# A change to a kernel

A Trainium2 kernel in raw Bass. Each change is traced through the code before it is run; then its result is given, and at the end why.

## The inputs

The reference program's inputs, by name, type and shape:

~~~text
x: float32 [1250, 1024]
src: int32 [20000]
dst: int32 [20000]
L0_gnn_W: float32 [1024, 1024]
L0_gnn_a: float32 [1, 2048]
L0_mix_w_query_left: float32 [1024, 1024]
L0_mix_w_query_right: float32 [1024, 1024]
L0_mix_w_key: float32 [1024, 1024]
L0_mix_w_value: float32 [1024, 1024]
L0_ffn_gate_W: float32 [1024, 8]
L0_ffn_gate_b: float32 [8]
L0_ffn_expert_W: float32 [8, 1024, 1024]
L0_ffn_expert_b: float32 [8, 1024]
~~~

## The kernel

This version passes the check below. Parts that the changes do not touch are left out, as marked.

~~~python
from contextlib import ExitStack
import concourse.bass as bass
from concourse import mybir
def gps_layer(nc, x, src, dst, gnn_W, gnn_a, w_ql, w_qr, w_key, w_value, gate_W, gate_b, expert_W, expert_b, out):
    f32, f32r = mybir.dt.float32, mybir.dt.float32r
    f16, bf16 = mybir.dt.float16, mybir.dt.bfloat16
    i32, i16, u8 = mybir.dt.int32, mybir.dt.int16, mybir.dt.uint8
    ALU, ACT, AX = mybir.AluOpType, mybir.ActivationFunctionType, mybir.AxisListType
    P = 128
    N, D = x.shape
    E = src.shape[0]
    NE = expert_b.shape[0]
    NT = (N + P - 1) // P
    KB = D // P
    HALF = 512
    NH = D // HALF
    MB = HALF // P
    ROWS = [min(P, N - t * P) for t in range(NT)]
    EP = 125
    EC = E // EP
    EH = EC // 2
    assert EP * EC == E
    NB = 7
    MERGE_Q = 9
    NTAB = 2
    CHC = 20
    NCH = EC // CHC
    TILE_CELLS = P * NT * P
    CELLS = NT * TILE_CELLS
    LATER = 1024.0
    assert EC % CHC == 0 and CHC % NTAB == 0 and EP < LATER and CELLS + P < 2 ** 24
# ... lines 32 to 38 stand in the diff
        lo = 0 if not QC else QC[-1][0] + QC[-1][1]
        QC.append((lo, ((N - lo) // (3 - c) + 1) // 2 * 2))
    QW = max(w for _, w in QC)
    assert sum(w for _, w in QC) == N and N % 2 == 0
    base = (nc.sbuf_base + 31) // 32 * 32
    RING, BIG, ACC, RAW, QT, SMALL = 0, 16384, 36864, 47104, 49152, 52224
    ctx = ExitStack()
    with ctx:
        def at(name, word, shape, dt=f32):
            return nc.alloc_sbuf_tensor_at(name, shape, dt, offset=base + 4 * word)
        small_at = [SMALL]
        def small(name, shape, dt=f32):
            words = 1
            for s in shape[1:]:
                words *= s
            if dt == f16:
                words = (words + 1) // 2
            t = at(name, small_at[0], shape, dt)
            small_at[0] += (words + 7) // 8 * 8
            assert base + 4 * small_at[0] <= nc.sbuf_usable_end
            return t
        def sem(name):
            return ctx.enter_context(nc.semaphore(name))
        w_hi = [at(f"w_hi{s}", RING + 8192 * s, [P, KB, HALF], f32r) for s in range(2)]
        w_lo = [at(f"w_lo{s}", RING + 8192 * s + 4096, [P, KB, HALF], f32r) for s in range(2)]
        kv_in = [at(f"kv_in{s}", RING + 8192 * s + 4096, [P, KB, HALF]) for s in range(2)]
        w_raw = at("w_raw", RAW, [P, 2, 2, HALF])
# ... lines 66 to 80 left out
        t_hi = at("t_hi", T0, [P, KB, HALF], f32r)
        t_lo = at("t_lo", T0 + 4096, [P, KB, HALF], f32r)
        kv_out = at("kv_out", T0 + 8192, [P, 4, HALF])
        xt_hi = at("xt_hi", BIG, [P, KB, N], f32r)
        xt_lo = at("xt_lo", BIG + KB * N, [P, KB, N], f32r)
        A = ACC
# ... lines 87 to 89 left out
        X = A + 6144
        qs = at("qs", X, [P, 3, QW])
        xm = at("xm", X + HALF, [P, 2, HALF])
# ... lines 93 to 95 left out
        assert X + 3 * HALF <= CNT and CNT + 2 * NT * P + 2 * P <= QT
        hs = at("hs", X, [P, 4, HALF])
        a_bc = at("a_bc", QT, [P, 2 * D])
        a_junk = at("a_junk", QT + 2 * D, [P, HALF])
# ... lines 100 to 102 left out
        K0 = RING + 12288
        zeros = at("zeros", K0, [P, NT * P])
        src_i = at("src_i", K0 + 1280, [P, 2, EP], i32)
        dst_i = at("dst_i", K0 + 1536, [P, 2, EP], i32)
        src_t = at("src_t", K0 + 1792, [P, 2, EP], i32)
        dst_t = at("dst_t", K0 + 2048, [P, 2, EP], i32)
        key_r = at("key_r", K0 + 2304, [P, 2, P])
        key_t = at("key_t", K0 + 2560, [P, 2, EP])
        ROW_AT = [QT, BIG + 17408]
        rows = [at(f"rows{i}", ROW_AT[i], [P, CHC * EP]) for i in range(2)]
        same = [at(f"same{i}", QT + 2504 + 64 * i, [P, EP], bf16) for i in range(4)]
        key_c = at("key_c", QT + 2760, [P, EC])
        assert NT * P <= 1280 and 2 * P <= 256 and CHC * EP <= 2504 and EP <= 128 and 2760 + EC <= 3072
# ... lines 116 to 119 left out
        assert EP <= 880 and CHC <= 32 and ACC + 2 * NUP <= RAW - 1024
        ATT_N = NT * P
        att_at = [(X + 1536, A + 4096, A + 4096 + ATT_N), (RING, RING + ATT_N, RING + 2 * ATT_N)]
# ... lines 123 to 125 left out
        assert A + 4096 + 2 * ATT_N <= X + HALF and X + 1536 + ATT_N <= CNT
        R2 = RING + 3 * ATT_N
# ... lines 128 to 131 left out
        xg = at("xg", R2 + 9 * D, [P, 2, KB, P])
        R3 = R2 + 11 * D
        gw = at("gw", R3, [P, KB, NE])
        att_sum = at("att_sum", R3 + KB * NE, [P, 2, P])
        att_part = at("att_part", R3 + KB * NE + 2 * P, [P, NT // 2, P])
        assert NT == 10 and R3 + KB * NE + 2 * P + NT // 2 * P <= BIG
        e_hi = [at("e_hi0", BIG, [P, KB, D], f32r), at("e_hi1", RING, [P, KB, D], f32r)]
        NLO = 3
        LO_AT = [[BIG + 2 * KB * D + (k + MB) % KB * D for k in range(KB)], [BIG + KB * D + k * D for k in range(KB)],
# ... lines 141 to 146 stand in the diff
        lt_hi = at("lt_hi", EX + D, [P, KB, P], f32r)
        lt_lo = at("lt_lo", EX + 2 * D, [P, KB, P], f32r)
        y = at("y", EX + 3 * D, [P, D])
        NBIAS = 4
        assert EX + 6 * D <= RAW
        pad_r = at("pad_r", SMALL - HALF, [P, NE, P], f16)
        pad_c = at("pad_c", EX + 3 * D + HALF, [P, NE, NSLOT], f16)
        G = RAW
        def gate(name, shape, dt=f32):
            nonlocal G
            words = 1
            for d in shape[1:]:
                words *= d
            if dt in (f16, bf16):
                words = (words + 1) // 2
            t = at(name, G, shape, dt)
            G += (words + 7) // 8 * 8
            assert G <= SMALL - HALF
            return t
# ... lines 166 to 184 left out
        p_lo = gate("p_lo", [P, 2, NT], f16)
# ... lines 186 to 190 left out
        io16 = gate("io16", [P, P], f16)
        p_h16 = gate("p_h16", [P, 2, NT], f16)
        tokv16 = gate("tokv16", [P, NT], f16)
        io_mid = at("io_mid", EX, [P, P, NT], f16)
        io_slot = at("io_slot", EX + P * NT // 2, [P, NSLOT, 2 * NT], f16)
        assert P * NT // 2 + NSLOT * NT <= D
        YB = G
        tok_r = gate("tok_r", [P, 2, P, NT], f16)
        tok_c = gate("tok_c", [P, NSLOT, 2 * NT], f16)
        tok_s = gate("tok_s", [P, NSLOT, 2 * NT], bf16)
        tok_w = gate("tok_w", [P, 2 * NT, 3, NSLOT], bf16)
        w_part = gate("w_part", [P, 3, 2 * NT], bf16)
        w_rest = gate("w_rest", [P, 2 * NT])
        yb = at("yb", YB, [P, D])
# ... lines 205 to 211 stand in the diff
        ones = small("ones", [P, P])
        stats = small("stats", [P, 2, 6])
        mvx = small("mvx", [P, 2, 2])
        sdx = small("sdx", [P, 2])
        mv = small("mv", [P, 2])
        mean = small("mean", [P, NT])
        rstd = small("rstd", [P, NT])
        nt1 = small("nt1", [P, 1])
        nt2 = small("nt2", [P, 1])
        al = small("al", [P, NT])
        ar = small("ar", [P, NT])
        rsum = small("rsum", [P, NT])
        SH = small_at[0]
        small_at[0] += 2 * EC
        addr_i = at("addr_i", SH, [P, EC], i32)
# ... lines 227 to 234 left out
        pad_t = at("pad_t", SH + 88, [P, NE])
        out_seen = at("out_seen", SH + 104, [P, NE])
        al2 = small("al2", [P, NH, NT])
        ar2 = small("ar2", [P, NH, NT])
        gb = small("gb", [P, NE])
        w12 = small("w12", [P, 2 * NT])
        bounds = small("bounds", [P, NE + 1], i32)
# ... lines 242 to 249 stand in the diff
        ps = ctx.enter_context(nc.psum_tensor("ps", [P, 8, HALF], f32))
        kv_d = nc.dram_tensor("kv_d", (D, D), f32).ap()
        mix_d = nc.dram_tensor("mix_d", (N, D), f32).ap()
        xn2_d = nc.dram_tensor("xn2_d", (N, D), f32).ap()
        h_d = nc.dram_tensor("h_d", (N, D), f32).ap()
        q_d = nc.dram_tensor("q_d", (D, N), f32).ap()
        al_d = nc.dram_tensor("al_d", (NT * P, 1), f32).ap()
        cnt_d = [nc.dram_tensor(f"cnt_d{i}", (CELLS + P, 1), f32).ap() for i in range(NTAB)]
        key_d = nc.dram_tensor("key_d", (E, 1), f32).ap()
        def half(w, h):
            return w.rearrange("(k p) n -> p k n", p=P)[:, :, h * HALF:(h + 1) * HALF]
# ... lines 261 to 272 left out
        for m in range(KB):
            lo, width = m * P, D - m * P
            cut = [width] if width <= HALF else [HALF, width - HALF]
# ... lines 276 to 282 left out
        XN_PARTS = [[(0, HALF), (HALF, D)]] + [[(0, D)]] * (NT - 1)
# ... lines 284 to 297 left out
        assert sorted(XT_FIRST) == sorted((t, g) for t in XT_ORDER[:XT_AHEAD] for g in range(2))
# ... lines 299 to 313 left out
        phase("Q", [("act", "dve")[i % 2] for i, _ in Q_SEQ])
# ... lines 315 to 337 left out
        def q_job(i, c):
            return first["Q"] + Q_SEQ.index((i, c))
# ... lines 340 to 376 left out
        s_gate_used, s_gate, s_gexp = sem("s_gate_used"), sem("s_gate"), sem("s_gexp")
        s_tri2, s_gtot, s_gtotp, s_toks, s_tokp, s_route = (sem(n) for n in (
            "s_tri2", "s_gtot", "s_gtotp", "s_toks", "s_tokp", "s_route"))
        s_er = [[sem(f"s_er{b}_{k}") for k in range(0, KB, 2)] for b in range(NLO)]
        s_wtab, s_wsum, s_wslot = sem("s_wtab"), sem("s_wsum"), sem("s_wslot")
        s_bias = [sem(f"s_bias{b}") for b in range(NBIAS)]
        s_ehi, s_elo = sem("s_ehi"), sem("s_elo")
# ... lines 384 to 389 stand in the diff
        s_chain = sem("s_chain")
        s_pool = sem("s_pool")
        block = ctx.enter_context(nc.Block())
        ring_free = {2: first["T0"] + KB, 3: first["KV0"] + 4, 4: first["KV0"] + KB, 5: first["T1"] + KB,
                     6: first["KV1"] + 4, 7: first["KV1"] + KB}
        GNN_END = gnn_job[NT - 1] + 3
        FIRST_LO = 4
# ... lines 397 to 408 left out
        assert NCH * CH_JOBS == 3 * KB
        @block.sync
        def _(sp):
# ... lines 412 to 424 left out
            def load_rows(c):
                if c >= 2:
                    sp.wait_ge(s_pos, c - 1)
                sp.dma_start(rows[c % 2][:, :], key_d[c * CHC * EP:(c + 1) * CHC * EP, :].rearrange("n o -> o n").partition_broadcast(P)
                             ).then_inc(s_row[c % 2], 16)
            u = 0
            for _ in range(2):
# ... lines 432 to 442 left out
            for _ in range(2):
# ... lines 444 to 448 left out
            for _ in range(2):
# ... lines 450 to 456 left out
            for h in range(NH):
                for m in range(KB):
# ... lines 459 to 463 left out
                    for _ in range(LOADS[m]):
# ... lines 465 to 469 left out
                    sp.dma_start(kv_d[m * P:(m + 1) * P, h * HALF:(h + 1) * HALF], kv_out[:, m % 4]).then_inc(s_kvs[m % 4], 16)
                if h == 0:
                    for _ in range(UNITS):
# ... lines 473 to 484 left out
            for h in range(NH):
                for t in range(NT):
                    n, w = NT * h + t, ROWS[t]
                    sp.wait_ge(*released(h_job(h, t)))
                    sp.dma_start(h_d[t * P:t * P + w, h * HALF:(h + 1) * HALF], hs[0:w, n % 4, :]).then_inc(s_hst[n % 4], 16)
# ... lines 490 to 516 left out
            def load_residual(j):
# ... lines 518 to 520 left out
                sp.dma_start(xm[0:ROWS[t], j % 2, :], x[t * P:t * P + ROWS[t], h * HALF:(h + 1) * HALF]).then_inc(s_xr[j % 2], 16)
# ... lines 522 to 537 left out
            for t in range(NT):
# ... lines 539 to 543 left out
                for h in range(NH):
                    sp.wait_ge(*released(mix_job(t, h)))
                    j = NH * t + h
                    sp.dma_start(mix_d[t * P:t * P + ROWS[t], h * HALF:(h + 1) * HALF], xm[0:ROWS[t], j % 2, :]).then_inc(s_ms[j % 2], 16)
                    if 1 <= j and j + 1 < NH * NT:
                        load_residual(j + 1)
                if t + 3 < NT:
                    sp.wait_ge(s_full, mix_job(t, 1) + 1)
                    load_tile(t + 3)
# ... lines 553 to 563 stand in the diff
                sp.wait_ge(s_z, t - 1)
                sp.dma_start(al_bc[:, t % 2, :], al_d[t * P:(t + 1) * P, :].rearrange("p o -> o p").partition_broadcast(P)).then_inc(s_alb[t % 2], 16)
            load_target(2)
            for t in range(NT + 1):
                if t < NT:
                    if t >= 2:
                        sp.wait_ge(s_x2s[t % 2], 16 * (t // 2))
                    sp.dma_start(x_in[0:ROWS[t], t % 2, :], mix_d[t * P:t * P + ROWS[t], :]).then_inc(s_mx[t % 2], 16)
# ... lines 572 to 579 left out
                if t == 4:
                    sp.wait_ge(s_full, first["GNN"])
                    load_expert(0, range(MB))
                if t == NT:
                    sp.wait_ge(s_full, GNN_END)
                    load_expert(0, range(MB, KB))
                if t >= 1:
                    i = t - 1
                    sp.wait_ge(s_xn2, NT + i + 1)
                    sp.dma_start(xn2_d[i * P:i * P + ROWS[i], :], xn2[0:ROWS[i], i % 2, :]).then_inc(s_xn2d[i % 2], 16)
                    sp.dma_start(out[i * P:i * P + ROWS[i], :], x_in[0:ROWS[i], i % 2, :]).then_inc(s_x2s[i % 2], 16)
            load_bias(0)
            load_bias(1)
            load_expert(1, range(KB))
            sp.wait_ge(s_gate_used, NT)
            for i in range(2):
# ... lines 596 to 602 stand in the diff
            for e in range(2, NBIAS):
                load_bias(e)
            for e in range(1, NE - 2):
                sp.wait_ge(s_mm, first_block[e] * 3)
                load_expert(e + 2, range(KB), running=e)
                if e + NBIAS - 1 < NE:
                    sp.wait_ge(s_ye, first_block[e] * 2 + 2)
                    load_bias(e + NBIAS - 1)
            for h in range(NH):
                sp.wait_ge(s_sc[h], first_block[NE] * 16 + 16)
            sp.sem_inc(s_passed, 1)
# ... lines 614 to 616 left out
        def _(pool):
            nc.gpsimd.memset(ident[:, :], 0.0).then_inc(s_pool, 1)
            nc.gpsimd.memset(ones[:, :], 1.0).then_inc(s_const, 1)
            pool.wait_ge(s_pool, 1)
            nc.gpsimd.affine_select(out=ident[:, :], in_=ident[:, :], compare_op=ALU.not_equal, fill=1.0,
# ... lines 622 to 636 left out
            for j in range(EC):
# ... lines 638 to 642 left out
                nc.gpsimd.indirect_dma_start(out=cnt_d[i], out_offset=bass.IndirectOffsetOnAxis(ap=addr_i[:, j:j + 1], axis=0),
                                             in_=times[:, j:j + 1], in_offset=None, compute_op=ALU.add).then_inc(s_scat[i], 16)
# ... lines 645 to 667 left out
            for t in range(NT + 2):
# ... lines 669 to 673 left out
                if t == NT:
                    nc.gpsimd.iota(io_mid[:, :, :], [[1, P], [0, NT]], base=0, channel_multiplier=0,
                                   allow_small_or_imprecise_dtypes=True).then_inc(s_iom, 1)
                    nc.gpsimd.iota(io_slot[:, :, :], [[1, NSLOT], [0, 2 * NT]], base=0, channel_multiplier=0,
# ... lines 678 to 698 left out
            pool.wait_ge(s_gpos, 1)
            step(G.tensor_scalar(last_p[:, :], g_cum[:, :], -1.0, float(P), ALU.add, ALU.mult))
            G.tensor_scalar(last_b[:, :], g_cum[:, :], -1.0, None, ALU.add)
            step(G.tensor_tensor(pad_n[:, :], g_pos[:, 0, :], last_p[:, :], ALU.subtract))
            step(G.tensor_scalar(pad_n[:, :], pad_n[:, :], -MID, -1.0, ALU.is_ge, ALU.mult))
            step(G.tensor_tensor(pad_n[:, :], pad_n[:, :], g_mask[:, 0, :], ALU.mult))
            G.tensor_scalar(pad_n[:, :], pad_n[:, :], 1.0, None, ALU.add).then_inc(s_non, 1)
            pool.wait_ge(s_route, 1)
# ... lines 707 to 712 stand in the diff
            step(G.tensor_tensor(pad_at[:, :], pad_pre[:, :], pad_0[:, :], ALU.add))
            step(G.tensor_tensor(pad_at[:, :], pad_at[:, :], last_p[:, :], ALU.subtract))
            step(G.tensor_scalar(pad_ok[:, :], pad_at[:, :], float(P), None, ALU.is_lt))
            step(G.tensor_tensor(pad_ok[:, :], pad_ok[:, :], pad_n[:, :], ALU.mult))
# ... lines 717 to 723 stand in the diff
            for h in range(NH):
# ... lines 725 to 747 stand in the diff
            def split_hi(u):
                c, r = divmod(u, UNITS)
                act.wait_ge(s_raw[u % 2], 16 * (u // 2 + 1))
                if c >= 2 and r == 0 and c in ring_free:
                    act.wait_ge(s_full, ring_free[c])
                nc.scalar.copy(w_hi[c % 2][:, 2 * r:2 * r + 2, :], w_raw[:, u % 2]).then_inc(s_whi, 1)
            def evac(n, dst_ap, rows=P, cols=HALF):
                act.wait_ge(s_full, n + 1)
                i = nc.scalar.copy(dst_ap, ps[0:rows, n % NB, 0:cols])
# ... lines 757 to 763 left out
            for t in range(NT):
                act.wait_ge(s_var, t + 1)
                nc.scalar.activation(sdx[0:ROWS[t], t % 2:t % 2 + 1], mvx[0:ROWS[t], t % 2, 1:2], ACT.Sqrt).then_inc(s_sd, 1)
                for p, (lo, hi) in enumerate(XN_PARTS[t]):
                    act.wait_ge(s_xn, XN_COUNT[t] + p + 1)
                    nc.scalar.copy(xn_hi[0:ROWS[t], t, lo:hi], acc[0:ROWS[t], t, lo:hi]).then_inc(s_xhi, 1)
            u = 0
            for _ in range(2):
                split_hi(u)
                u += 1
            for i, (m, lo, w) in enumerate(G_PIECES):
                off = UPPER[m] + lo - m * P
                evac(first["G"] + i, gu_hi[:, off:off + w], cols=w)
                if i == NB - 1:
                    for _ in range(2):
# ... lines 779 to 782 left out
            for h in range(NH):
                for m in range(KB):
# ... lines 785 to 787 left out
                    for _ in range(splits("T", h, m)):
                        split_hi(u)
                        u += 1
                for m in range(KB):
                    for _ in range(splits("KV", h, m)):
                        split_hi(u)
                        u += 1
            def xt_high(parts):
                for t, g in parts:
# ... lines 797 to 799 left out
                    nc.scalar.copy(xt_hi[:, MB * g:MB * g + MB, t * P:t * P + w],
                                   ps[:, n % NB, :].rearrange("p (b c) -> p b c", c=P)[:, :, 0:w]).then_inc(s_hi, 1)
            xt_high(XT_FIRST)
            def q_hi_split(i):
                act.wait_ge(s_q[i % 3], 16 * (i // 3 + 1))
                w = P if i < NQ else ROWS[i - NQ]
                nc.scalar.copy(q_hi[i % 3][:, :, 0:w], q_in[i % 3][:, :, 0:w]).then_inc(s_qhi, 1)
            for h in range(NH):
                for t in range(NT):
# ... lines 809 to 812 left out
                    evac(h_job(h, t), hs[0:ROWS[t], n % 4, :], rows=ROWS[t])
# ... lines 814 to 823 left out
            for i in range(NQ):
                if 1 <= i and i + 2 < NQ:
                    q_hi_split(i + 2)
                if 1 <= i <= 2 * UNITS:
                    h, r = divmod(i - 1, UNITS)
                    act.wait_ge(s_kvu[i - 1], 16)
                    nc.scalar.copy(w_hi[h][:, 2 * r:2 * r + 2, :], kv_in[h][:, 2 * r:2 * r + 2, :]).then_inc(s_kvhi, 1)
# ... lines 831 to 836 left out
            def h_split(t):
                act.wait_ge(s_x[t], 48)
                nc.scalar.copy(h_hi[0:ROWS[t], t, :], h_in[0:ROWS[t], t, :]).then_inc(s_hhi, 1)
            for t in range(NT):
# ... lines 841 to 847 left out
                if t == NT - 1:
                    act.wait_ge(s_full, mix_job(NT - 3, 1) + 1)
                    act.wait_ge(s_att, 1)
                    nc.scalar.copy(att_hi[0][:, :, :], att[0][:, :, :]).then_inc(s_atthi, 1)
                    h_split(t)
            def nodes_out(i):
# ... lines 854 to 857 left out
                for h in range(NH):
                    n = gnn_half(i, h)
                    act.wait_ge(s_full, n + 1)
                    c = slice(h * HALF, (h + 1) * HALF)
# ... lines 862 to 864 left out
            def gate_in(i):
# ... lines 866 to 868 left out
                for g in range(2):
                    n = tr_job[i] + g
                    act.wait_ge(s_full, n + 1)
                    nc.scalar.copy(xg[:, i % 2, MB * g:MB * g + MB, 0:w],
                                   ps[:, n % NB, :].rearrange("p (b c) -> p b c", c=P)[:, :, 0:w]).then_inc(s_free_act, 1)
            for t in range(NT + 1):
                if 1 <= t < NT:
# ... lines 876 to 878 left out
                    nc.scalar.copy(att_hi[t % 2][:, :, :], att[t % 2][:, :, :]).then_inc(s_atthi, 1)
                if t >= 2:
                    nodes_out(t - 2)
                if t + 1 < NT:
                    act.wait_ge(s_z, t + 2)
                    v = att[(t + 1) % 2][:, :, :]
                    nc.scalar.activation(v, v, ACT.Exp, scale=-1.0).then_inc(s_e, 1)
                if t >= 4:
# ... lines 887 to 893 stand in the diff
                nc.scalar.copy(lt_hi[:, MB * g:MB * g + MB, :],
                               ps[:, 4 + g, :].rearrange("p (b c) -> p b c", c=P)).then_inc(s_lhi, 1)
            gate_in(NT - 3)
            nodes_out(NT - 1)
            act.wait_ge(s_full, GNN_END)
            expert_hi(0, range(0, 1))
            gate_in(NT - 2)
            expert_hi(0, range(1, FIRST_LO))
# ... lines 902 to 904 left out
            nc.scalar.activation(g_p[:, :, :], g_p[:, :, :], ACT.Exp).then_inc(s_gexp, 1)
            act.wait_ge(s_gate_used, NT)
            for i in range(2):
                act.wait_ge(s_x2s[i], 16 * (NT // 2))
                act.wait_ge(s_xn2d[i], 16 * (NT // 2))
            expert_hi(1, range(FIRST_LO))
            act.wait_ge(s_nonp, 1)
# ... lines 912 to 917 stand in the diff
                if e + 1 < NE:
                    if e >= 1:
                        act.wait_ge(s_mm, first_block[e] * 3)
                    expert_hi(e + 1, range(0 if e else FIRST_LO, AHEAD[e]))
                def left_weighed(i):
                    act.wait_ge(s_sc[0], i * 16 + 16)
                    act.wait_ge(s_ye, i * 2 + 3)
                    act.sem_inc(s_passed, 1)
                    nc.scalar.activation(y[:, 0:HALF], yb[:, 0:HALF], ACT.Copy, scale=w_slot[:, bass.ds(i, 1)]).then_inc(s_y[0], 1)
                with act.Fori(first_block[e], first_block[e + 1]) as i:
# ... lines 928 to 937 left out
        def _(dve):
# ... lines 939 to 953 left out
            def norm_stats(t):
                w, v = ROWS[t], mvx[0:ROWS[t], t % 2, :]
                dve.wait_ge(s_x[t], 16)
                for g in range(2):
                    i = nc.vector.bn_stats(stats[0:w, g, :], acc[0:w, t, g * HALF:(g + 1) * HALF])
# ... lines 959 to 992 left out
            link(V.scalar_tensor_tensor(key_r[j_, :, 0:EP], dst_i[j_, :, :], float(NT * P), src_i[j_, :, :], ALU.mult, ALU.add))
            V.scalar_tensor_tensor(key_r[j_, :, 0:EP], key_t[j_, :, :], float(TILE_CELLS - P), key_r[j_, :, 0:EP],
# ... lines 995 to 999 left out
            for _ in range(2):
# ... lines 1001 to 1004 left out
            for _ in range(2):
# ... lines 1006 to 1017 left out
            def edge_times(job):
# ... lines 1019 to 1021 left out
                for k in range(CUTS[part], CUTS[part + 1]):
# ... lines 1023 to 1025 left out
                    V.scalar_tensor_tensor(same[j % len(same)][:, :], rows[c % 2][:, k * EP:(k + 1) * EP], key_c[:, j:j + 1],
# ... lines 1027 to 1033 left out
            for h in range(NH):
                for m in range(KB):
# ... lines 1036 to 1041 left out
                    for _ in range(splits("T", h, m)):
# ... lines 1043 to 1045 left out
                for m in range(KB):
                    for _ in range(splits("KV", h, m)):
# ... lines 1048 to 1063 left out
            def xt_low(parts):
                for t, g in parts:
# ... lines 1066 to 1070 left out
                    evac_lo(n, xt_lo[:, MB * g:MB * g + MB, t * P:t * P + w],
                            ps[:, n % NB, :].rearrange("p (b c) -> p b c", c=P)[:, :, 0:w],
                            xt_hi[:, MB * g:MB * g + MB, t * P:t * P + w])
# ... lines 1074 to 1082 left out
            for h in range(NH):
                for t in range(NT):
                    w, n = ROWS[t], NT * h + t
                    c = slice(h * HALF, (h + 1) * HALF)
# ... lines 1087 to 1089 left out
                    i = V.tensor_tensor_reduce(out=a_junk[0:w, :], in0=hs[0:w, n % 4, :], in1=a_bc[0:w, D + h * HALF:D + (h + 1) * HALF],
# ... lines 1091 to 1173 left out
            for t in range(NT + 2):
# ... lines 1175 to 1187 left out
                if 2 <= t < NT + 2:
                    pieces = [(NH - 1, slice(0, D))] if i < NT - 1 else [(h, slice(h * HALF, (h + 1) * HALF)) for h in range(NH)]
# ... lines 1190 to 1203 left out
                if 2 <= t < NT + 2:
                    dve.wait_ge(s_x2, i + 1)
                    for g in range(0 if i < NT - 1 else 1, 2):
                        last = nc.vector.bn_stats(stats[0:w, g, :], x2v[:, g * HALF:(g + 1) * HALF])
                    link(last)
                    link(nc.vector.bn_aggr(mv[0:w, :], stats[0:w, :, :].rearrange("p a b -> p (a b)")))
                    nc.vector.tensor_scalar(mv[0:w, 1:2], mv[0:w, 1:2], LN_EPS, None, ALU.add).then_inc(s_var, 1)
                    dve.wait_ge(s_sd, NT + i + 1)
                    link(nc.vector.tensor_tensor(nt1[0:w, :], nt2[0:w, :], nt2[0:w, :], ALU.mult))
                    link(nc.vector.tensor_tensor(nt1[0:w, :], nt1[0:w, :], mv[0:w, 1:2], ALU.mult))
                    link(nc.vector.tensor_scalar(nt1[0:w, :], nt1[0:w, :], -0.5, 1.5, ALU.mult, ALU.add))
                    link(nc.vector.tensor_tensor(nt1[0:w, :], nt1[0:w, :], nt2[0:w, :], ALU.mult))
                    if i >= 2:
                        dve.wait_ge(s_full, tr_job[i - 2] + 2)
# ... lines 1218 to 1223 stand in the diff
                    dve.wait_ge(s_ehi, KB * e + k + 1)
                    V.tensor_tensor(e_lo[e % NLO][k][:, :], e_raw[e % NLO][k][:, :], e_hi[e % 2][:, k, :].bitcast(f32),
                                    ALU.subtract).then_inc(s_elo, 1)
# ... lines 1227 to 1232 stand in the diff
            V.tensor_copy(tokv16[:, :], tokv[:, :])
            expert_lo(0, range(FIRST_LO))
            dve.wait_ge(s_gate_used, NT)
            gps = ps[:, 7, 0:NT * NE].rearrange("p (t e) -> p t e", e=NE)
            def over_experts(v):
                return v.unsqueeze(2).to_broadcast([P, NT, NE])
            def over_tiles(v):
                return v.unsqueeze(1).to_broadcast([P, NT, NE])
# ... lines 1241 to 1247 left out
            link(V.tensor_reduce(g_m[:, :], S, AX.X, ALU.max))
            def choose(pick, scores, top):
                link(V.tensor_tensor(g_key[:, :, :], scores, over_experts(top), ALU.is_ge))
                link(V.tensor_tensor(g_key[:, :, :], g_key[:, :, :], over_tiles(rank[:, :]), ALU.mult))
                link(V.tensor_reduce(g_t[:, :], g_key[:, :, :], AX.X, ALU.max))
# ... lines 1253 to 1255 left out
            link(V.tensor_reduce(g_m2[:, :], g_s2[:, :, :], AX.X, ALU.max))
# ... lines 1257 to 1260 left out
            V.tensor_reduce(g_tot[:, :], g_in[:, :, :], AX.X, ALU.add).then_inc(s_gtot, 1)
# ... lines 1262 to 1274 left out
            link(V.scalar_tensor_tensor(g_place[:, :], g_nb[:, :], float(P), ps[:, 7, 0:NE], ALU.mult, ALU.add))
# ... lines 1276 to 1278 left out
            link(V.tensor_reduce(p_f[:, :, :], g_prod[:, :, :, :], AX.X, ALU.add))
            link(V.tensor_scalar(p_hi[:, :, :], p_f[:, :, :], 1.0 / P, ROUND, ALU.mult, ALU.add))
            link(V.tensor_scalar(p_h16[:, :, :], p_hi[:, :, :], -ROUND, None, ALU.add))
            link(V.scalar_tensor_tensor(p_lo[:, :, :], p_h16[:, :, :], -float(P), p_f[:, :, :], ALU.mult, ALU.add))
            def over_slots(v):
                return v.unsqueeze(1).to_broadcast([P, NSLOT, 2 * NT])
# ... lines 1285 to 1288 left out
            for c in range(2):
                last = V.tensor_tensor(tok_c[:, :, c * NT:(c + 1) * NT], tok_s[:, :, c * NT:(c + 1) * NT],
                                       tokv16[:, :].unsqueeze(1).to_broadcast([P, NSLOT, NT]), ALU.mult)
            last.then_inc(s_toks, 1)
            token_rows(1).then_inc(s_toks, 1)
            dve.wait_ge(s_gexp, 1)
            V.tensor_reduce(g_t[:, :], g_p[:, :, :], AX.X, ALU.add)
            V.scalar_tensor_tensor(pad_0[:, :], g_nb[:, :], float(P), ps[:, 7, NE:2 * NE], ALU.mult, ALU.add)
# ... lines 1297 to 1302 stand in the diff
            def block_lo(i, g):
# ... lines 1304 to 1309 stand in the diff
            link(V.scalar_tensor_tensor(both, g_t[:, :].unsqueeze(1).to_broadcast([P, 2, NT]), W_THRES, both, ALU.mult, ALU.max))
            link(V.tensor_tensor(g_t[:, :], w12[:, 0:NT], w12[:, NT:2 * NT], ALU.add))
            link(V.reciprocal(g_t[:, :], g_t[:, :]))
            link(V.scalar_tensor_tensor(g_t[:, :], g_t[:, :], 1.0 / TOPK, valid[:, :], ALU.mult, ALU.mult))
            link(V.tensor_tensor(both, both, g_t[:, :].unsqueeze(1).to_broadcast([P, 2, NT]), ALU.mult))
            link(V.tensor_copy(w_part[:, 0, :], w12[:, :]))
            link(V.tensor_tensor(w_rest[:, :], w12[:, :], w_part[:, 0, :], ALU.subtract))
            link(V.tensor_copy(w_part[:, 1, :], w_rest[:, :]))
            link(V.tensor_tensor(w_rest[:, :], w_rest[:, :], w_part[:, 1, :], ALU.subtract))
            link(V.tensor_copy(w_part[:, 2, :], w_rest[:, :]))
            for j in range(3):
# ... lines 1321 to 1326 stand in the diff
            link(V.tensor_tensor(pad_r[:, :, :], io16[:, :].unsqueeze(1).to_broadcast([P, NE, P]),
                                 pad_at[:, :].unsqueeze(2).to_broadcast([P, NE, P]), ALU.is_equal))
            V.tensor_tensor(pad_c[:, :, :], last_c[:, :, :], pad_t[:, :].unsqueeze(2).to_broadcast([P, NE, NSLOT]), ALU.mult).then_inc(s_pad, 1)
            for g in range(2):
                block_lo(0, g)
            expert_lo(0, range(FIRST_LO, KB))
            dve.wait_ge(s_padp, 1)
            link(V.tensor_tensor(slot_f[:, :], ps[:, 6, 64:64 + NSLOT], slot_f[:, :], ALU.add))
            for h in range(NH):
                V.tensor_scalar(row_of[:, h, :], slot_f[:, :], float(NH), float(h), ALU.mult, ALU.add).then_inc(s_rows, 1)
            dve.wait_ge(s_wsum, 1)
            V.tensor_reduce(w_slot[:, :], ps[:, 7, 0:3 * NSLOT].rearrange("p (j s) -> p s j", j=3), AX.X, ALU.add).then_inc(s_wslot, 1)
            first_block = [0]
            for e in range(NE):
                if e + 1 < NE:
                    expert_lo(e + 1, range(AHEAD[e]))
                first_block.append(dve.value_load(bounds[0:1, e + 1:e + 2], min_val=1, max_val=NBLK))
                dve.wait_ge(s_bias[e % NBIAS], 16 * (e // NBIAS + 1))
                def right_weighed(i):
                    c = slice(HALF, D)
                    dve.wait_ge(s_sc[1], i * 16 + 16)
                    dve.wait_ge(s_ye, i * 2 + 4)
                    V.tensor_scalar(y[:, c], yb[:, c], w_slot[:, bass.ds(i, 1)], None, ALU.mult).then_inc(s_y[1], 1)
                with dve.Fori(first_block[e], first_block[e + 1]) as i:
                    for h in range(NH):
                        c = slice(h * HALF, (h + 1) * HALF)
# ... lines 1353 to 1358 stand in the diff
                        if h == 1 and e < NE - 1:
                            right_weighed(i)
                if e + 1 < NE:
                    expert_lo(e + 1, range(AHEAD[e], KB))
        @block.tensor
        def _(pe):
            def bank_free(n):
# ... lines 1366 to 1381 left out
            for t in range(NT):
                for i in range(NB):
                    m, lo, w = G_PIECES[i]
                    for p, (start, _) in enumerate(XN_PARTS[t]):
# ... lines 1386 to 1394 left out
            def key_columns():
                pe.wait_ge(s_key, 1)
                pe.wait_ge(s_fill, 1)
                for g in range(2):
                    last = nc.tensor.transpose(ps[:, 7, g * EH:(g + 1) * EH], key_r[0:EH, g, :], ident[0:EH, 0:EH])
                last.then_inc(s_keyp, 1)
            pe.wait_ge(s_const, 3)
            for i, keys in enumerate(LOW_BANKS):
                for part, (g, n) in enumerate(((gu_hi, first["LOW"] + 2 * i), (gu_lo, first["LOW"] + 2 * i + 1))):
# ... lines 1404 to 1407 left out
                    for j, (row, col) in enumerate(keys):
                        off = UPPER[col] + (row - col) * P
                        last = nc.tensor.transpose(ps[:, n % NB, j * P:(j + 1) * P], g[:, off:off + P].bitcast(f32), ident[:, :])
# ... lines 1411 to 1417 left out
            for h in range(NH):
# ... lines 1419 to 1431 left out
                for m in range(KB):
                    c = 3 * h + 1 + m // MB
                    if m % MB == 0:
# ... lines 1435 to 1437 left out
                    col = (m % MB) * P
# ... lines 1439 to 1444 left out
            def transposes(n, tile, g, w):
                for b in range(MB):
                    last = nc.tensor.transpose(ps[:, n % NB, b * P:b * P + w], tile[0:w, (MB * g + b) * P:(MB * g + b + 1) * P],
                                               ident[0:w, 0:w])
# ... lines 1449 to 1492 left out
            def gate(i):
                w = ROWS[i]
                if i == 0:
                    pe.wait_ge(s_gw, 32)
                pe.wait_ge(*released(tr_job[i] + 1))
                for k in range(KB):
                    last = nc.tensor.matmul(ps[0:w, 7, i * NE:(i + 1) * NE], xg[:, i % 2, k, 0:w], gw[:, k, :],
                                            start=(k == 0), stop=(k == KB - 1))
                last.then_inc(s_gate_used, 1)
# ... lines 1502 to 1507 left out
            def nodes_half(t, h):
                w, n = ROWS[t], gnn_half(t, h)
                bank_free(n)
                for d in range(NT):
                    r = ROWS[d]
                    last = three(ps[0:w, n % NB, :], att_hi[t % 2][0:r, d, 0:w], att_lo[t % 2][0:r, d, 0:w],
                                 h_hi[0:r, d, h * HALF:(h + 1) * HALF], h_lo[0:r, d, h * HALF:(h + 1) * HALF], d, NT - 1)
# ... lines 1515 to 1547 left out
            first_block = [0] + [pe.value_load(bounds[0:1, e:e + 1], min_val=0, max_val=NBLK) for e in range(1, 6)]
            for c in range(2):
                pe.wait_ge(s_toks, c + 1)
                for t in range(NT):
                    last = nc.tensor.matmul(ps[:, 2, 0:NSLOT], tok_r[:, c, :, t], tok_c[:, :, c * NT + t],
                                            start=(t + c == 0), stop=(t == NT - 1 and c == 1))
            last.then_inc(s_tokp, 1)
            pe.wait_ge(s_non, 1)
            nc.tensor.matmul(ps[:, 6, 0:NE], tri2[:, :], pad_n[:, :], start=True, stop=True).then_inc(s_nonp, 1)
            for e in range(6, NE + 1):
                first_block.append(pe.value_load(bounds[0:1, e:e + 1], min_val=0, max_val=NBLK))
# ... lines 1559 to 1569 stand in the diff
                    last = nc.tensor.matmul(ps[:, 7, 0:3 * NSLOT], tok_r[:, c, :, t],
                                            tok_w[:, c * NT + t, :, :].rearrange("p a b -> p (a b)"),
                                            start=(c + t == 0), stop=(c == 1 and t == NT - 1))
            last.then_inc(s_wsum, 1)
            pe.wait_ge(s_pad, 1)
            for e in range(NE):
                last = nc.tensor.matmul(ps[:, 6, 64:64 + NSLOT], pad_r[:, e, :], pad_c[:, e, :], start=(e == 0), stop=(e == NE - 1))
            last.then_inc(s_padp, 1)
            for e in range(NE):
                with pe.Fori(first_block[e], first_block[e + 1]) as i:
                    for h in range(NH):
                        c = slice(h * HALF, (h + 1) * HALF)
                        pe.wait_ge(s_ye, i * 2 + (1 + h))
                        for k in range(KB):
                            if h == 0 and k % MB == 0:
                                pe.wait_ge(s_llo, i * 2 + (k // MB + 1))
                            if h == 0:
                                pe.wait_ge(s_elo, KB * e + k + 1)
                            last = three(ps[:, h, :], lt_hi[:, k, :], lt_lo[:, k, :], e_hi[e % 2][:, k, c], e_lo[e % NLO][k][:, c],
# ... lines 1589 to 1599 stand in the diff
    import numpy as np
    import concourse.bacc as bacc
    from concourse.bass_utils import run_bass_kernel_spmd
    nc = bacc.Bacc("TRN2", target_bir_lowering=False, num_devices=1)
    arrays, args = {}, []
    for name in _INS:
        a = np.ascontiguousarray(inputs[name])
        arrays["in_" + name] = a
# ... lines 1608 to 1612 left out
~~~

## The check

Each version is built for the chip and then run in the instruction-level simulator with its race detector on. The run must end, and the outputs must be finite and agree with the reference within bounds. A version can fail by a data race, a semaphore race, a deadlock, NaN or inf, wrong values, a read of memory that it has not written, or a refusal by the build. The simulator fills memory that was never written with NaN and refuses most reads of bytes that still belong to an earlier tile.

## Change 1, to the kernel above

~~~diff
--- before.py
+++ after.py
@@ -32,7 +32,10 @@
     NEG_SLOPE, GNN_EPS, LN_EPS, GATE_EPS, W_THRES, TOPK = 0.1, 1e-5, 1e-5, 1e-4, 0.1, 2
     NBLK = (TOPK * N + NE * P) // P
     NSLOT = NBLK + 2
-    AT_ONCE = 3
+    AT_ONCE = 2
+    QD = 32
+    NQD = P // QD
+    QK = D // NQD
     F32_MAX = 3.4028234e38
     QC = []
     for c in range(3):
@@ -141,6 +144,8 @@
                  [RING + KB * D + k * D for k in range(KB)]]
         e_lo = [[at(f"e_lo{b}_{k}", LO_AT[b][k], [P, D], f32r) for k in range(KB)] for b in range(NLO)]
         e_raw = [[at(f"e_raw{b}_{k}", LO_AT[b][k], [P, D]) for k in range(KB)] for b in range(NLO)]
+        e_two = [[at(f"e_two{b}_{k}", LO_AT[b][k], [P, 2, D]) for k in range(0, KB, 2)] for b in range(NLO)]
+        assert all(LO_AT[b][k + 1] == LO_AT[b][k] + D for b in range(NLO) for k in range(0, KB, 2))
         assert BIG + 2 * KB * D + MB * D == A and MB * D == 4096
         EX = BIG + 3 * KB * D
         gx = at("gx", EX, [P, D])
@@ -205,7 +210,9 @@
         bias = [at(f"bias{b}", word, [P, D]) for b, word in enumerate((EX + 4 * D, EX + 5 * D, YB + D, RAW + 3 * NT * NE))]
         assert YB + 2 * D <= G and RAW + 3 * NT * NE + D <= YB
         slot_f = gate("slot_f", [P, NSLOT])
-        slot_e = gate("slot_e", [P, NSLOT])
+        quad_of = gate("quad_of", [P, NQD, NSLOT], i32)
+        sel = at("sel", X + HALF, [P, NQD, P], f16)
+        gp = at("gp", RING + (2 * KB - 1) * D, [P, KB, P])
         row_of = at("row_of", RAW + 2 * NT * NE, [P, NH, NSLOT], i32)
         assert NH * NSLOT <= NT * NE
         ident = small("ident", [P, P])
@@ -242,8 +249,10 @@
         tok_of = small("tok_of", [P, NSLOT], i32)
         w_slot = small("w_slot", [P, NSLOT])
         last_c = at("last_c", EX + 3 * D, [P, NE, NSLOT], f16)
-        tok_now = small("tok_now", [P, 1], i32)
-        row_put = small("row_put", [P, NH], i32)
+        tok_now = small("tok_now", [P, NQD, 1], i32)
+        tok_f = small("tok_f", [P, NSLOT], f16)
+        quad = small("quad", [P, 1])
+        row_put = small("row_put", [P, NH, 1], i32)
         hexp = small("hexp", [P, 1])
         rank = small("rank", [P, NE])
         warm = small("warm", [P, 1])
@@ -384,6 +393,7 @@
         s_gx, s_tok, s_tr, s_lhi, s_llo, s_mm, s_ye = (sem(n) for n in (
             "s_gx", "s_tok", "s_tr", "s_lhi", "s_llo", "s_mm", "s_ye"))
         s_passed = sem("s_passed")
+        s_tokf, s_quadp, s_quad, s_gp = sem("s_tokf"), sem("s_quadp"), sem("s_quad"), sem("s_gp")
         s_put, s_y, s_sc = sem("s_put"), [sem(f"s_y{h}") for h in range(2)], [sem(f"s_sc{h}") for h in range(2)]
         s_gpos, s_non, s_nonp, s_pre, s_padt, s_pad, s_padp, s_rows, s_step = (sem(n) for n in (
             "s_gpos", "s_non", "s_nonp", "s_pre", "s_padt", "s_pad", "s_padp", "s_rows", "s_step"))
@@ -553,11 +563,14 @@
             for b in range(2):
                 sp.wait_ge(s_ms[b], 16 * len(range(b, NH * NT, 2)))
             def load_expert(e, rows, running=None):
-                for k in rows:
+                for k in rows[::2]:
                     if running is not None and k == AT_ONCE:
-                        sp.wait_ge(s_gx, first_block[running] * 16 + 32)
+                        sp.wait_ge(s_gx, first_block[running] * 64 + 80)
                     b = e % NLO
-                    sp.dma_start(e_raw[b][k][:, :], expert_W[e, k * P:(k + 1) * P, :]).then_inc(s_er[b][k // 2], 16)
+                    for q in range(NQD):
+                        sp.dma_start(e_two[b][k // 2][q * QD:(q + 1) * QD, :, :],
+                                     expert_W[e, q * QK + k * QD:q * QK + (k + 2) * QD, :].rearrange("(c i) n -> i c n", i=QD)
+                                     ).then_inc(s_er[b][k // 2], 16)
             def load_bias(e):
                 sp.dma_start(bias[e % NBIAS][:, :], expert_b[e:e + 1, :].partition_broadcast(P)).then_inc(s_bias[e % NBIAS], 16)
             def load_target(t):
@@ -596,7 +609,9 @@
                 sp.wait_ge(s_x2s[i], 16 * (NT // 2))
                 sp.wait_ge(s_xn2d[i], 16 * (NT // 2))
             sp.wait_ge(s_gx, 16)
-            load_expert(2, range(KB))
+            load_expert(2, range(KB - 2))
+            sp.wait_ge(s_tr, 2)
+            load_expert(2, range(KB - 2, KB))
             sp.wait_ge(s_bounds, 1)
             first_block = [sp.value_load(bounds[0:1, e:e + 1], min_val=0, max_val=NBLK) for e in range(NE + 1)]
             sp.wait_ge(s_wslot, 1)
@@ -707,6 +722,11 @@
             def gather_rows(index):
                 nc.gpsimd.indirect_dma_start(out=gx[:, :], out_offset=None, in_=xn2_d,
                                              in_offset=bass.IndirectOffsetOnAxis(ap=index, axis=0)).then_inc(s_gx, 16)
+            def gather_quads(index):
+                for t in range(NQD):
+                    nc.gpsimd.indirect_dma_start(out=gx[:, t * QK:(t + 1) * QK], out_offset=None,
+                                                 in_=xn2_d.rearrange("n (b k) -> (n b) k", b=NQD),
+                                                 in_offset=bass.IndirectOffsetOnAxis(ap=index[t], axis=0)).then_inc(s_gx, 16)
             gather_rows(tok_of[:, 0:1])
             pool.wait_ge(s_non, 1)
             pool.wait_ge(s_pre, 1)
@@ -717,7 +737,8 @@
             G.tensor_tensor(pad_t[:, :], pad_ok[:, :], tokv[:, 0:1].to_broadcast([P, NE]), ALU.mult).then_inc(s_padt, 1)
             blocks = pool.value_load(bounds[0:1, NE:NE + 1], min_val=NE, max_val=NBLK)
             pool.wait_ge(s_tr, 2)
-            gather_rows(tok_of[:, 1:2])
+            pool.wait_ge(s_quad, 1)
+            gather_quads([quad_of[:, t, 1:2] for t in range(NQD)])
             pool.wait_ge(s_rows, NH)
             for h in range(NH):
                 pool.dma_start(out_seen[:, NE // NH * h:NE // NH * (h + 1)], out[0:P, NE // NH * h:NE // NH * (h + 1)]).then_inc(s_sc[h], 16)
@@ -725,23 +746,24 @@
                 pool.wait_ge(s_sc[h], 16)
             with pool.Fori(0, blocks) as i:
                 pool.wait_ge(s_tr, i * 2 + 4)
-                nc.gpsimd.tensor_copy(tok_now[:, :], tok_of[:, bass.ds(i + 2, 1)]).then_inc(s_tok, 1)
+                nc.gpsimd.tensor_copy(tok_now[:, :, :], quad_of[:, :, bass.ds(i + 2, 1)]).then_inc(s_tok, 1)
+                for h in range(NH):
+                    pool.wait_ge(s_sc[h], i * 16 + 16)
+                    pool.sem_inc(s_passed, 1)
+                nc.gpsimd.tensor_copy(row_put[:, :, :], row_of[:, :, bass.ds(i, 1)]).then_inc(s_put, 1)
                 pool.wait_ge(s_tok, i + 1)
                 pool.sem_inc(s_passed, 1)
-                gather_rows(tok_now[:, :])
+                gather_quads([tok_now[:, t, :] for t in range(NQD)])
+                pool.wait_ge(s_put, i + 1)
+                pool.sem_inc(s_passed, 1)
                 for h in range(NH):
                     c = slice(h * HALF, (h + 1) * HALF)
-                    pool.wait_ge(s_sc[h], i * 16 + 16)
-                    pool.sem_inc(s_passed, 1)
-                    nc.gpsimd.tensor_copy(row_put[:, h:h + 1], row_of[:, h, bass.ds(i, 1)]).then_inc(s_put, 1)
-                    pool.wait_ge(s_put, i * 2 + (1 + h))
-                    pool.sem_inc(s_passed, 1)
                     pool.wait_ge(s_y[h], i + 2)
                     pool.sem_inc(s_passed, 1)
                     nc.gpsimd.indirect_dma_start(out=out.rearrange("n (h c) -> (n h) c", h=NH),
-                                                 out_offset=bass.IndirectOffsetOnAxis(ap=row_put[:, h:h + 1], axis=0),
+                                                 out_offset=bass.IndirectOffsetOnAxis(ap=row_put[:, h, :], axis=0),
                                                  in_=y[:, c], in_offset=None, compute_op=ALU.add).then_inc(s_sc[h], 16)
-            pool.wait_ge(s_gx, blocks * 16 + 32)
+            pool.wait_ge(s_gx, blocks * 64 + 80)
             pool.sem_inc(s_passed, 1)
         @block.scalar
         def _(act):
@@ -887,7 +909,7 @@
                     gate_in(t - 4)
             def expert_hi(e, rows):
                 for k in rows:
-                    act.wait_ge(s_er[e % NLO][k // 2], 32 * (e // NLO + 1))
+                    act.wait_ge(s_er[e % NLO][k // 2], 16 * NQD * (e // NLO + 1))
                     nc.scalar.copy(e_hi[e % 2][:, k, :], e_raw[e % NLO][k][:, :]).then_inc(s_ehi, 1)
             def block_hi(i, g):
                 act.wait_ge(s_tr, i * 2 + (g + 1))
@@ -912,6 +934,10 @@
             nc.scalar.copy(pad_pre[:, :], ps[:, 6, 0:NE]).then_inc(s_pre, 1)
             act.wait_ge(s_bounds, 1)
             first_block = [act.value_load(bounds[0:1, e:e + 1], min_val=0, max_val=NBLK) for e in range(NE + 1)]
+            act.wait_ge(s_gx, 16)
+            for g in range(2):
+                nc.scalar.copy(gp[:, MB * g:MB * g + MB, :].rearrange("p c (q i) -> p c q i", q=NQD),
+                               gx[:, :].rearrange("p (q c i) -> p c q i", q=NQD, c=KB)[:, MB * g:MB * g + MB, :, :]).then_inc(s_gp, 1)
             for g in range(2):
                 block_hi(0, g)
             for e in range(NE):
@@ -1218,6 +1244,9 @@
                         dve.wait_ge(s_xn2d[i % 2], 16 * (i // 2))
                     nc.vector.tensor_scalar(xn2[0:w, i % 2, :], x2v, mv[0:w, 0:1], nt1[0:w, :],
                                             ALU.subtract, ALU.mult).then_inc(s_xn2, 1)
+                if t == NT - 1:
+                    for q in range(NQD):
+                        V.tensor_copy(sel[:, :, q * QD:(q + 1) * QD], ident[:, :].rearrange("p (t j) -> p t j", t=NQD))
             dve.wait_ge(s_tri2, 5)
             def expert_lo(e, rows):
                 for k in rows:
@@ -1227,6 +1256,8 @@
             g_one, g_two = g_pick[:, 0], g_pick[:, 1]
             V.memset(sc[:, :, :], 0.0)
             V.memset(g_ends[:, :], 0.0)
+            for q in range(NQD):
+                V.memset(quad[q * QD:(q + 1) * QD, :], float(q))
             V.memset(bounds[:, 0:1], 0)
             link(V.tensor_scalar(valid[:, :], tok[:, :], float(N), None, ALU.is_lt))
             link(V.scalar_tensor_tensor(tokv[:, :], tok[:, :], 1.0, valid[:, :], ALU.add, ALU.mult))
@@ -1297,6 +1328,7 @@
             dve.wait_ge(s_tokp, 1)
             V.tensor_scalar(tok_of[:, :], ps[:, 2, 0:NSLOT], -1.0, 0.0, ALU.add, ALU.max).then_inc(s_route, 1)
             V.tensor_scalar(slot_f[:, :], ps[:, 2, 0:NSLOT], -1.0, None, ALU.add)
+            V.tensor_scalar(tok_f[:, :], ps[:, 2, 0:NSLOT], -1.0, 0.0, ALU.add, ALU.max).then_inc(s_tokf, 1)
             dve.sem_inc(s_ye, 2)
             dve.sem_inc(s_y[0], 1)
             dve.sem_inc(s_y[1], 1)
@@ -1304,6 +1336,9 @@
                 dve.wait_ge(s_lhi, i * 2 + (g + 1))
                 V.tensor_tensor(lt_lo[:, MB * g:MB * g + MB, :], ps[:, 4 + g, :].rearrange("p (b c) -> p b c", c=P),
                                 lt_hi[:, MB * g:MB * g + MB, :].bitcast(f32), ALU.subtract).then_inc(s_llo, 1)
+            def block_turned(g):
+                V.transpose(ps[:, 4 + g, :].rearrange("p (c t j) -> p c t j", c=MB, t=NQD),
+                            gx[:, :].rearrange("p (t c i) -> p c t i", t=NQD, c=KB)[:, MB * g:MB * g + MB, :, :]).then_inc(s_tr, 1)
             both = w12[:, :].rearrange("p (c t) -> p c t", c=2)
             link(V.tensor_tensor(g_prod[:, :, :, :], g_pick[:, :, :, :], g_p[:, :, :].unsqueeze(1).to_broadcast([P, 2, NT, NE]), ALU.mult))
             link(V.tensor_reduce(both, g_prod[:, :, :, :], AX.X, ALU.add))
@@ -1321,6 +1356,9 @@
                 last = V.tensor_tensor(tok_w[:, :, j, :], tok_s[:, :, :].rearrange("p s t -> p t s"),
                                        w_part[:, j, :].unsqueeze(2).to_broadcast([P, 2 * NT, NSLOT]), ALU.mult)
             last.then_inc(s_wtab, 1)
+            dve.wait_ge(s_quadp, 1)
+            V.tensor_scalar(quad_of[:, :, :], ps[:, 3, 0:NQD * NSLOT].rearrange("p (t s) -> p t s", t=NQD), float(NQD), quad[:, 0:1],
+                            ALU.mult, ALU.add).then_inc(s_quad, 1)
             dve.wait_ge(s_padt, 1)
             V.tensor_tensor(last_c[:, :, :], io16[:, 0:NSLOT].unsqueeze(1).to_broadcast([P, NE, NSLOT]),
                             last_b[:, :].unsqueeze(2).to_broadcast([P, NE, NSLOT]), ALU.is_equal)
@@ -1353,6 +1391,10 @@
                         dve.wait_ge(s_y[h], i + 1)
                         dve.wait_ge(s_mm, i * 3 + (1 + 2 * h))
                         V.tensor_tensor(yb[:, c], ps[:, h, :], bias[e % NBIAS][:, c], ALU.add).then_inc(s_ye, 1)
+                        if h == 0:
+                            dve.wait_ge(s_gx, i * 64 + 80)
+                            for g in range(2):
+                                block_turned(g)
                         if h == 1 and e == NE - 1:
                             right_weighed(i)
                         block_lo(i + 1, h)
@@ -1559,11 +1601,18 @@
             def block_transposes(g):
                 for b in range(MB):
                     k = MB * g + b
-                    last = nc.tensor.transpose(ps[:, 4 + g, b * P:(b + 1) * P], gx[:, k * P:(k + 1) * P], ident[:, :])
+                    last = nc.tensor.transpose(ps[:, 4 + g, b * P:(b + 1) * P],
+                                               gp[:, k, :], ident[:, :])
                 last.then_inc(s_tr, 1)
-            pe.wait_ge(s_gx, 16)
             for g in range(2):
+                pe.wait_ge(s_gp, g + 1)
                 block_transposes(g)
+            pe.wait_ge(s_tokf, 1)
+            for t in range(NQD):
+                last = nc.tensor.matmul(ps[:, 3, t * NSLOT:(t + 1) * NSLOT],
+                                        sel[:, t, :], tok_f[:, :],
+                                        start=True, stop=True)
+            last.then_inc(s_quadp, 1)
             pe.wait_ge(s_wtab, 1)
             for c in range(2):
                 for t in range(NT):
@@ -1589,11 +1638,6 @@
                                          k, KB - 1)
                             if k == KB - 1 or (h == 1 and k == MB - 1):
                                 last.then_inc(s_mm, 1)
-                        if h == 0:
-                            pe.wait_ge(s_gx, i * 16 + 32)
-                            pe.wait_ge(s_llo, i * 2 + 2)
-                            for b in range(2):
-                                block_transposes(b)
 _INS = ["x", "src", "dst", "L0_gnn_W", "L0_gnn_a", "L0_mix_w_query_left", "L0_mix_w_query_right", "L0_mix_w_key",
         "L0_mix_w_value", "L0_ffn_gate_W", "L0_ffn_gate_b", "L0_ffn_expert_W", "L0_ffn_expert_b"]
 def kernel(**inputs):
~~~

### Trace

**Step 1. The hunks.**
- Constants: `AT_ONCE` 3→2; `QD`=32, `NQD`=4, `QK`=D/4=256. (D=1024: NH=2, KB=8, MB=4.)
- `e_two`: paired views over `LO_AT`.
- `slot_e` goes; `quad_of`, `sel` (X+HALF) and `gp` (RING+15·D) arrive.
- Small: `tok_now` [P,4,1], `tok_f` f16, `quad`, `row_put` reshaped.
- Semaphores `s_tokf, s_quadp, s_quad, s_gp`.
- SP: `load_expert` in pairs, four DMAs each; last pair of expert 2 behind `s_tr` 2.
- Pool: `gather_quads`, new `s_gx` totals, reordered loop.
- ACT: `s_er` count 64, copy gx→gp.
- DVE: `sel`, `quad`, `tok_f`, `quad_of`, `block_turned` into banks 4/5.
- PE: transposes from `gp`, four matmuls into bank 3, loop transposes removed.

**Step 2. Do weights and activations keep the same contraction order?** Partition q·32+i of chunk k receives weight row q·256+k·32+i: the source `expert_W[e, q*QK+k*QD : +(k+2)*QD]` viewed "(c i) n -> i c n" has 64 rows, and c=1 is chunk k+1. For block 0, gp[token, c, q, i] = gx[token, q·256+c·32+i], so its PE transpose places that feature on partition q·32+i. These match.

**Step 3. Blocks 1 and later.** sel[k,t,q·32+j] = ident[k,t·32+j], so the matmul gives tok_f[t·32+j,s] on partition q·32+j. Then `quad_of` = 4·tok+q. The source "(n b) k" puts xn2[tok, q·256..] into gx[q·32+j, t·256..]. The 32×32 transposes take (c,t,i) to (c,t,j): partition q·32+i, column t·32+j becomes xn2[tok(t·32+j), q·256+c·32+i]. This is the same order as block 0. NT=10 bounds tokens below 1280, exact in f16, and the products are with 0 or 1. Indices stay at most 4·tok+3, inside 4N rows.

**Step 4. Expert load counts.** Per pair 4 DMAs ×16 = 64, and ACT waits `16 * NQD * (e // NLO + 1)`: the full total, so no partial completion passes. `rows[::2]` of range(4), range(4,8), range(6), range(6,8) are all even starts. `k == AT_ONCE` is k=2, reached; a value of 3 would have been skipped. LO_AT[0] uses (k+4)%8, so pairs stay adjacent and the new assert holds.

**Step 5. Does gp collide?** gp is words 15360–16383, the same as LO_AT[2][7]. `load_expert(2, range(KB-2))` stops at chunk 5; chunks 6 and 7 wait for `s_tr` 2, after PE read gp. R2=3840 and R3=15104, so att_sum and att_part lie there earlier. The gp copy waits `s_gx` 16, behind `s_route`, issued by DVE after GNN and routing. BIG=16384 is not crossed. Closed.

**Step 6. Does sel collide?** sel spans A+6656 to A+6911. att[0]'s low copies end at A+6656 by the printed assert, and X+1536=A+7680 is beyond. `xm` was there; SP waits all `s_ms` before the `x_in` loads that DVE consumes. lt_lo is EX+2D=A+6144 to A+7168 and overlaps sel. The first `block_lo(0, g)` follows `dve.wait_ge(s_quadp, 1)`, which PE raises after its last sel read. Lines 93–95, 123–125 and 128–131 are left out, so a further tenant cannot be excluded.

**Step 7. Bank 3 and operands.** 4·NSLOT, with NE=8 (pad_r fits HALF) and NBLK at most 28, is about 120 columns. Each group has `start=True` and finishes alone, in disjoint columns. Earlier DVE readers precede `s_tokf`; ACT readers precede `s_gp`. DVE reads once `s_quadp` arrives. f16 meets f16; one PSUM input; i32 output in SBUF. The `quad` memsets precede many linked operations.

**Step 8. Startup deadlock?** ACT: `s_pre`, `s_bounds`, then `s_gx` 16 (Pool's first gather, before Pool waits for `s_pre`), then s_gp. PE: s_gp, s_tokf, s_quadp, s_wtab. DVE raises s_tokf and s_wtab before waiting s_quadp; next `s_padt`, which Pool raises before waiting s_tr 2 and s_quad. No cycle.

**Step 9. gx loop counts.** First gather 16, second 80, iteration i brings 80+64(i+1). DVE at block i waits 64i+80: i=0 →80, i=5 →400, last i=blocks−1 → 64·blocks+16. Pool's end wait is 64·blocks+80, the exact total. Pool reuses gx at s_tr 2i+4: PE gave 2, DVE 2(i+1) by block i. Four gathers share a semaphore, but every wait asks for the complete group, and the next group waits for DVE's reads. The largest slot is blocks+1 < NSLOT.

**Step 10. Could two engines incrementing s_tr race?** DVE's first increment follows s_mm 1, which PE reaches after its two. Ordered.

**Step 11. Banks 4/5 without PE's removed waits.** Before `block_turned` at i, DVE waits s_mm 3i+1; that matmul followed PE's wait for s_llo 2i+2, hence both block_lo(i) reads, and those followed ACT's s_lhi. ACT reads bank 4+g only after its own s_tr. While ACT reads bank 4, DVE writes bank 5. block_lo(i+1,0) then waits s_lhi 2i+3. Protection of lt_hi against block i's second half sits in left-out lines 928–937; the needed s_mm increments remain.

**Step 12. Pool reorder.** At i it waits s_sc 16i+16: the dummy reads for i=0, else scatter i−1, already issued. That also frees row_put. s_put now rises once per trip and its wait is i+1. tok_now is free, as s_tr 2i+4 implies gather i−1 completed. DVE at i needs gather i−1, which needs scatters of i−2, whose weighing was in ACT's and DVE's trips i−2. No cycle. SP's s_gx wait for f=first_block[running] is met by gather f−1, before expert e+2 is needed.

**Step 13. Build.** `tok_f` adds 16 words and `quad` 8 to small; quad_of adds roughly 90 words over slot_e. The gate total depends on left-out lines. `V.transpose` writes PSUM in fp32, a 4-byte dtype, from SBUF with three free dimensions; the Trainium skill's VectorE page describes DVE transpose as 32×32 blocks and lists SBUF as its destination, while its PSUM page allows VectorE 4-byte writes. Nothing printed refuses it. The ACT copy has three free dims on both sides.

**Step 14. Weighing.** No fault is established. Remaining doubts are the PSUM destination of the transpose, the gate total, and unseen tenants near sel. The riskiest new access is DVE's write into banks 4/5, closed by `dve.wait_ge(s_mm, i * 3 + (1 + 2 * h))` together with PE's `s_llo` wait and `dve.wait_ge(s_gx, i * 64 + 80)`. The forecast is a pass.

Verdict before the run: it passes the check (chance of passing: 77 in 100).

### Result

The version read memory that it had not written, or went out of bounds.

~~~text
RuntimeError: Attempt to read data for sbuf tensor e_raw0_0_146 (id: 103) accessed memory that's potentially conflicting with
  - e_two0_0_170 (line 51, 
~~~

## Trying a fix

The message, cut after "line 51, ", names a read of `e_raw0_0` that meets bytes held by `e_two0_0`; the cut 51 belongs to the `e_two0_0` entry. Both tensors start at `LO_AT[0][0]`. In the change, `load_expert` writes through `e_two[b][k // 2]`, but `expert_hi` still copies from `e_raw[e % NLO][k]`, and `expert_lo` subtracts from it. The semaphore orders write before read, yet the bytes belong to the tensor that wrote them, so the first `e_raw` read is refused. The new destination in `load_expert` sets this off. A repair has to load and read through one tensor. Reading half `k % 2` of `e_two` keeps the paired DMAs and the counts of 64; writing through `e_raw` would split them. The DVE read has the same slip and is mended too.

~~~diff
--- before.py
+++ after.py
@@ -911,5 +911,5 @@
                 for k in rows:
                     act.wait_ge(s_er[e % NLO][k // 2], 16 * NQD * (e // NLO + 1))
-                    nc.scalar.copy(e_hi[e % 2][:, k, :], e_raw[e % NLO][k][:, :]).then_inc(s_ehi, 1)
+                    nc.scalar.copy(e_hi[e % 2][:, k, :], e_two[e % NLO][k // 2][:, k % 2, :]).then_inc(s_ehi, 1)
             def block_hi(i, g):
                 act.wait_ge(s_tr, i * 2 + (g + 1))
@@ -1252,5 +1252,5 @@
                 for k in rows:
                     dve.wait_ge(s_ehi, KB * e + k + 1)
-                    V.tensor_tensor(e_lo[e % NLO][k][:, :], e_raw[e % NLO][k][:, :], e_hi[e % 2][:, k, :].bitcast(f32),
+                    V.tensor_tensor(e_lo[e % NLO][k][:, :], e_two[e % NLO][k // 2][:, k % 2, :], e_hi[e % 2][:, k, :].bitcast(f32),
                                     ALU.subtract).then_inc(s_elo, 1)
             g_one, g_two = g_pick[:, 0], g_pick[:, 1]
~~~

Both readers now name the tensor that the DMAs wrote, at the same addresses and in the same order; no count or space total moves. A new risk is that `e_lo` takes one half of `e_two` while the other half is still to be read, which needs ownership by bytes; `kv_in` and `w_lo` likely share their space that way already. The run stopped early, so the transpose into PSUM or a left-out tenant near `sel` may still fail. A pass is more likely. Chance of passing: 77 in 100.

The patched version passed the check.

The pass confirms that `e_two` can be read by halves while `e_lo` takes the other half, which the forecast had rested on a likely reading of left-out lines. It was not run on a chip. The patch only quiets the check: addresses, order and bytes are as before. It gives up nothing of the change; `e_raw` stays allocated with no printed user. Neither hunk was tested alone.

## Why change 1 failed

The rule, from the check's statement and the message, is that most reads through one tensor are refused while their bytes belong to another, even at equal addresses. Before the change the DMA wrote `e_raw` itself, so both readers used the writer's tensor. A chip has only addresses, and ACT awaits all four DMAs' increments, so on the code only the checker objects; not run on a chip.

The trace in hindsight. Step 4 went wrong. It examined the expert load's counts, strides and adjacency ("LO_AT[0] uses (k+4)%8, so pairs stay adjacent") and stopped at the address. Step 1 is false where it calls `e_two` "paired views": `at(...)` allocates a new tensor each time. Searching for `e_raw` in the changed code shows two printed readers, `expert_hi` and `expert_lo`, and no remaining printed writer: the only one is the `sp.dma_start` line that the diff removes.

Step 14 then ranked the transpose's PSUM destination, the gate total and tenants near `sel` as the doubts. The patched version keeps all three unchanged, so none of them fails this check; that pass settles nothing about the chip. Steps 5 and 6 also weighed overlaps by timing and address alone; that did no harm there, since `gp` and `sel` are each read under the name that writes them. The recounted values 64 for `s_er` and 64·blocks+80 for `s_gx` stand.

To carry over. When a change redirects a write to a new tensor allocated over the same address, list every reader of the old name: if the bytes that one reads were last written through the new tensor, this checker in most cases refuses the read even where addresses and semaphores are right.
